# A change to a kernel

A Trainium2 kernel in raw Bass. Each change is traced through the code before it is run; then its result is given, and at the end why.

## The inputs

From the reference program:

~~~python
kernel_name = 'mk_flamingo_gated_d2_seqx_r4_afc3c6'
~~~

The reference program's inputs, by name, type and shape:

~~~text
x: float32 [32, 100, 256]
ctx_768: float32 [32, 361, 192]
mask_BxS2_bk0: bool [32, 361]
g_xattn: float32 [2]
g_ffn: float32 [2]
L0_xattn_Wq: float32 [256, 512]
L0_xattn_Wk: float32 [192, 512]
L0_xattn_Wv: float32 [192, 512]
L0_xattn_Wo: float32 [512, 256]
L0_xattn_bo: float32 [256]
L0_ffn_moe_router: float32 [256, 8]
L0_ffn_moe_w13: float32 [8, 256, 1024]
L0_ffn_moe_w2: float32 [8, 512, 256]
L1_xattn_ln_x_g: float32 [192]
L1_xattn_ln_x_b: float32 [192]
L1_xattn_ln_l_g: float32 [256]
L1_xattn_ln_l_b: float32 [256]
L1_xattn_qn_g: float32 [64]
L1_xattn_kn_g: float32 [64]
L1_xattn_Wq: float32 [256, 256]
L1_xattn_Wkv: float32 [512, 192]
L1_xattn_Wlkv: float32 [512, 256]
L1_xattn_Wo: float32 [256, 256]
L1_xattn_bo: float32 [256]
L1_ffn_Wg: float32 [16, 256]
L1_ffn_W1: float32 [16, 256, 256]
L1_ffn_b1: float32 [16, 256]
L1_ffn_W2: float32 [16, 256, 256]
L1_ffn_b2: float32 [16, 256]
L1_ffn_W3: float32 [16, 256, 256]
L1_ffn_b3: float32 [16, 256]
~~~

## The kernel

This version passes the check below. Parts that the changes do not touch are left out, as marked.

~~~python
from contextlib import ExitStack
import numpy as np
import concourse.bass as bass
from concourse import mybir
F32 = mybir.dt.float32
I32 = mybir.dt.int32
U32 = mybir.dt.uint32
U8 = mybir.dt.uint8
ALU = mybir.AluOpType
ACT = mybir.ActivationFunctionType
AX = mybir.AxisListType.X
B, N, D = 32, 100, 256
S, C = 361, 192
TOKENS = B * N
P = 128
SPARE = P
CH = 121
NCH = 3
SP = CH * NCH
# ... lines 20 to 26 stand in the diff
GROUPS, TOPG = 4, 2
ROUTE_SCALE = 2.5
LN_EPS = 1e-5
RMS_EPS = 1e-8
NEG = -1e30
def most_tiles(experts, top):
    return (TOKENS * top + experts * (P - 1)) // P
class Lane:
    def __init__(self, sem, events, step=1):
        self.sem, self.events, self.step = sem, list(events), step
        self.seen = 0
        assert len(set(self.events)) == len(self.events)
    def post(self, ins, event):
        assert self.events[self.seen % len(self.events)] == event, (self.sem, event, self.seen)
        self.seen += 1
        ins.then_inc(self.sem, self.step)
    def wait(self, eng, rnd, event):
        k = (self.events.index(event) + 1) * self.step
        value = rnd * (len(self.events) * self.step) + k
# ... lines 46 to 51 stand in the diff
    for engine, off, fn in steps:
        if engine == name:
# ... lines 54 to 67 left out
def build(nc, a, out):
    top = ExitStack()
    dram = {}
    for n, e, t in ((0, E0, most_tiles(E0, TOP0)), (1, E1, most_tiles(E1, TOP1))):
        rows = e * REGION + (t + 3) * P
        dram[f"table{n}"] = nc.dram_tensor(f"table{n}", (rows, 2), I32, kind="Internal").ap()
        dram[f"xn{n}"] = nc.dram_tensor(f"xn{n}", (TOKENS + SPARE, D), F32, kind="Internal").ap()
    dram["acc0"] = nc.dram_tensor("acc0", (TOKENS + SPARE, D), F32, kind="Internal").ap()
    dram["acc1"] = out
    def maker(stack):
        def sb(name, shape, dt=F32):
            return stack.enter_context(nc.sbuf_tensor(name, list(shape), dt))
        def ps(name, shape):
            return stack.enter_context(nc.psum_tensor(name, list(shape), F32))
        def lane(name, events, step=1):
            return Lane(stack.enter_context(nc.semaphore(name)), events, step)
        return sb, ps, lane
    with top:
        sb, ps, lane = maker(top)
        c = dict(
            settled=top.enter_context(nc.semaphore("settled")),
            ident=sb("ident", [P, P]), before=sb("before", [N, N]), ones=sb("ones", [N, N]),
# ... lines 90 to 95 left out
            wq1=sb("wq1", [P, 2, I1]), wkv1=sb("wkv1", [CK, 2, 2 * I1]), wlkv1=sb("wlkv1", [P, 2, 2 * I1]),
# ... lines 97 to 123 left out
def setup(nc, maker, a, dram, c):
    stack = ExitStack()
    with stack:
        sb, ps, lane = maker(stack)
# ... lines 128 to 132 left out
        st = lane("setup_stores", ["s"], 16)
        w_ready = c["w_ready"]
        with nc.Block() as block:
# ... lines 136 to 179 left out
                dve.post(v.tensor_tensor(c["qk_s"][:, :], c["qk_g"][:, 0:1], c["qk_g"][:, 1:2], ALU.mult), "c1")
                dve.wait(v, 0, "c1")
                v.tensor_scalar(c["qk_s"][:, :], c["qk_s"][:, :], DH ** -0.5, None, ALU.mult)
# ... lines 183 to 186 left out
            def _(s):
                pool.wait(s, 0, "i")
                for n in range(2):
# ... lines 190 to 196 left out
                    s.dma_start(dram[f"xn{n}"][TOKENS:TOKENS + SPARE], zero[:, :]).then_inc(st.sem, 16)
                    s.dma_start(dram[f"acc{n}"][TOKENS:TOKENS + SPARE], zero[:, :]).then_inc(st.sem, 16)
                    st.seen += 2
                s.wait_ge(w_ready.sem, 16 * c["w_loads"])
                act.post(s.activation(c["tg"][:, :], c["gates"][:, :], ACT.Tanh), "tg")
                s.wait_ge(st.sem, 16 * st.seen)
def attention(nc, maker, a, dram, c, layer):
    L0 = layer == 0
# ... lines 205 to 211 stand in the diff
    table, acc, xn_rows = dram[f"table{layer}"], dram[f"acc{layer}"], dram[f"xn{layer}"]
    ident, neghalf = c["ident"], c["neghalf"]
    L = str(layer)
    stack = ExitStack()
    with stack:
        sb, ps, lane = maker(stack)
        psS = ps("psS" + L, [P, 2, 512])
        psT = ps("psT" + L, [P, 2, 512])
        psO = ps("psO" + L, [P, 512])
# ... lines 221 to 223 left out
        xb = sb("xb" + L, [N, 2, D])
        st = sb("st" + L, [N, 6])
        mv = sb("mv" + L, [N, 2])
        rstd = sb("rstd" + L, [N, 2])
        xn = sb("xn_a" + L, [N, 2, D])
# ... lines 229 to 240 stand in the diff
        st1 = sb("st1" + L, [N, 6])
        mv1 = sb("mv1" + L, [N, 2])
# ... lines 243 to 255 left out
        slot = sb("slot" + L, [N, 2, TOP1, 2], I32)
        slot_w = slot[:, :, :, 1].bitcast(F32)
# ... lines 258 to 275 stand in the diff
            gtop = sb("gtop", [N, 8])
            gidx = sb("gidx", [N, 8], U32)
# ... lines 278 to 280 left out
        ld_x = lane("ld_x" + L, ["x"], 16)
        ld_c = lane("ld_c" + L, ["c"] if L0 else ["c0", "c1", "m"], 16)
# ... lines 283 to 317 stand in the diff
                   "sum", "rcp", "w2", "w3"])
        Y_dve = lane("Y_dve" + L, ["x1", "stat", "mv", "xm"] + router + ["tok", "slot", "hit", "pos", "posi"])
        Y_act = lane("Y_act" + L, ["xt", "e"])
        Y_pool = lane("Y_pool" + L, ["ve", "rstd"])
        def bank(par, use):
            j = uses.index(use)
            before = (uses[j - 2], 0) if j >= 2 else (uses[j - 2 + len(uses)], 1)
            return psJ[:, (par * len(uses) + j) % 2, :], before
# ... lines 326 to 333 stand in the diff
                ready(v, b)
                dve.post(v.bn_stats(stt[:, :], src), stat)
                dve.wait(v, b, stat)
# ... lines 337 to 350 left out
        def p_bias(steps, off, par):
            def g0(g, b):
                ld_x.wait(g, b, "x")
                Y_dve.wait(g, b - 2, "x1")
                P_pool.post(g.tensor_tensor(xb[:, par, :], x[:, par, :], bo[:, :], ALU.add), "xb")
            steps.append(("pool", off, g0))
# ... lines 357 to 363 stand in the diff
            ph = bank(par, use)[0]
            def pe(t, b):
                ld_c.wait(t, b, "c")
                free_bank(t, b, par, use)
                for k in range(2):
                    mm = t.matmul(ph[:, 0:SP], c["wk0"][:, k, m * P:(m + 1) * P], cT[:, par, k, :], start=k == 0, stop=k == 1)
                P_pe.post(mm, use)
            def ac(s, b):
                P_pe.wait(s, b, use)
                P_act.post(s.activation(kT[:, par, m, :], ph[:, 0:SP], ACT.Copy), use)
            steps += [("pe", off, pe), ("act", off, ac)]
        def p_v0(steps, off, par, ch):
            use = f"v{ch}"
            ph = bank(par, use)[0]
            def pe(t, b):
                free_bank(t, b, par, use)
                for k in range(2):
                    mm = t.matmul(ph[0:CH, :], cT[:, par, k, ch * CH:(ch + 1) * CH], c["wv0"][:, k, :], start=k == 0, stop=k == 1)
                P_pe.post(mm, use)
            def dv(v, b):
# ... lines 384 to 393 stand in the diff
                P_pe.post(mm, "xt")
# ... lines 395 to 400 stand in the diff
                for m in range(pairs):
                    for k in range(2):
                        mm = t.matmul(pq[:, m * N:(m + 1) * N], c["wq0"][:, k, m * P:(m + 1) * P], xT[:, k, :],
                                      start=k == 0, stop=k == 1)
                P_pe.post(mm, "q")
            def dv(v, b):
                P_pe.wait(v, b, "q")
                for half in range(2):
                    r = slice(half * DH, (half + 1) * DH)
# ... lines 410 to 458 stand in the diff
                ph = bank(par, "lt")[0]
                for k in range(2):
                    ins = s.activation(lT[:, k, :], ph[:, k * N:(k + 1) * N], ACT.Identity,
                                       bias=c["lt_b"][:, k:k + 1], scale=c["lt_g"][:, k:k + 1])
                P_act.post(ins, "lt")
# ... lines 464 to 470 stand in the diff
                        mm = t.transpose(ph[0:CK, j * CH:(j + 1) * CH], cn[:, par, j, k * CK:(k + 1) * CK], ident[0:CH, 0:CH])
                    P_pe.post(mm, f"ct{k}")
                def ac(s, b, k=k):
                    P_pe.wait(s, b, f"ct{k}")
                    ph = bank(par, f"ct{k}")[0]
                    P_act.post(s.activation(cTn[:, k, :], ph[0:CK, 0:SP], ACT.Identity,
# ... lines 477 to 554 stand in the diff
                if L0:
                    X_act.wait(t, b if p else b - 1, f"e{(hh - 2) % heads}")
                else:
                    X_dve.wait(t, b if p else b - 1, f"a{(hh - 2) % heads}")
                X_pe.post(t.matmul(psS[0:N, h, 0:keys], qz[:, par, hh, :], kT[:, par, p, :], start=True, stop=True), f"s{hh}")
            q2 = (2 * p) % 4
            def dv(v, b):
                if L0:
                    X_pe.wait(v, b, f"s{2 * p + 1}")
# ... lines 564 to 570 stand in the diff
                    settle(v, c)
                    X_dve.post(v.tensor_tensor_reduce(prob[:, hh, :], psS[0:N, h, 0:keys], mb[:, par, :], 1.0, -3e38,
                                                      ALU.add, ALU.max, nm[:, hh:hh + 1]), f"a{hh}")
                X_dve.wait(v, b, f"a{2 * p + 1}")
                X_dve.post(v.tensor_scalar(nm[:, q2:q2 + 2], nm[:, q2:q2 + 2], -1.0, None, ALU.mult), f"m{p}")
            def ac(s, b, h):
                hh = 2 * p + h
# ... lines 578 to 584 stand in the diff
                X_act.post(s.activation(dst, src, ACT.Exp, bias=nm[:, q:q + 1], accum_out=rs[:, q:q + 1]), f"e{hh}")
# ... lines 586 to 590 left out
        def x_norm(steps, off, par, p):
            q2 = (2 * p) % 4
            def dv(v, b):
                X_act.wait(v, b, f"e{2 * p + 1}")
                X_dve.post(v.reciprocal(rc[:, q2:q2 + 2], rs[:, q2:q2 + 2]), f"r{p}")
            def po(g, b):
                X_dve.wait(g, b, f"r{p}")
                settle(g, c)
                for h in range(2):
                    q = q2 + h
                    X_pool.post(g.tensor_scalar(prob[:, q, :], prob[:, q, :], rc[:, q:q + 1], 1.0, ALU.mult, ALU.mult),
# ... lines 602 to 641 stand in the diff
                for half in range(2):
                    r = slice(half * DH, (half + 1) * DH)
                    ins = s.activation(oT[r, p, :], psO[r, half * N:(half + 1) * N], ACT.Copy)
                X_act.post(ins, f"o{p}")
            steps += [("pe", off, pe), ("act", off, ac)]
        def y_out(steps, off, par):
# ... lines 648 to 653 left out
            def dv(v, b):
                Y_pe.wait(v, b, "wo")
                P_pool.wait(v, b, "xb")
                st_x.wait(v, b - 2, "xm")
                Y_dve.post(v.scalar_tensor_tensor(x1[:, par, :], psY[0:N, 0:D], tg_x, xb[:, par, :], ALU.mult, ALU.add), "x1")
# ... lines 659 to 671 stand in the diff
                for k in range(2):
                    mm = t.transpose(psY[:, k * N:(k + 1) * N], xm[:, par, k * P:(k + 1) * P], ident[0:N, 0:N])
                Y_pe.post(mm, "xt")
            def ac(s, b):
                Y_pe.wait(s, b, "xt")
                Y_act.post(s.activation(xmT[:, :, :], psY[:, 0:2 * N].rearrange("p (k n) -> p k n", k=2), ACT.Copy), "xt")
            steps += [("pe", off, pe), ("act", off, ac)]
        def y_route(steps, off, par):
            def pe(t, b):
                Y_act.wait(t, b, "xt")
                for k in range(2):
                    mm = t.matmul(psY[0:N, 0:experts_n], xmT[:, k, :], wr[:, k, :], start=k == 0, stop=k == 1)
                Y_pe.post(mm, "lg")
# ... lines 685 to 734 left out
                seq(v, b, v.tensor_reduce(tmp[:, 0:1], top_v[:, 0:topk], AX, ALU.add), "sum")
# ... lines 736 to 744 left out
        def y_dispatch(steps, off, par):
            def pe(t, b):
                Y_dve.wait(t, b, "cho")
                t.matmul(psY[0:N, 0:experts_n], c["before"][:, :], chosen[:, 0:experts_n], start=True, stop=True)
                Y_pe.post(t.matmul(psY[0:N, 2 * E1:2 * E1 + experts_n], c["ones"][:, :], chosen[:, 0:experts_n],
                                   start=True, stop=True, skip_group_check=True), "rk")
            def dv(v, b):
# ... lines 752 to 764 left out
                Y_dve.wait(v, b, "pos")
                Y_dve.post(v.tensor_copy(pos[:, par, 0:topk], pos_f[:, 0:topk]), "posi")
            def po(g, b):
                Y_dve.wait(g, b, "posi")
                st_s.wait(g, b - 1, f"k{topk - 1}")
                settle(g, c)
                for k in range(topk):
# ... lines 772 to 836 stand in the diff
        with nc.Block() as block:
# ... lines 838 to 876 stand in the diff
                v.memset(prob[:, :, :], 0.0)
                for e in range(experts_n):
                    v.memset(c["base"][:, e:e + 1], float(e * REGION))
                if L0:
                    v.memset(cT[:, :, :, :], 0.0)
# ... lines 882 to 891 stand in the diff
            def _(t):
                init.wait(t, 0, "i")
                rounds("pe", t)
            @block.gpsimd
            def _(g):
# ... lines 897 to 904 stand in the diff
    E, topk, F = (E0, TOP0, F0) if L0 else (E1, TOP1, F1)
    NT = most_tiles(E, topk)
    table, acc, xn_rows = dram[f"table{layer}"], dram[f"acc{layer}"], dram[f"xn{layer}"]
    ident = c["ident"]
# ... lines 909 to 911 left out
    KF = F // P
# ... lines 913 to 916 left out
        sb, ps, lane = maker(stack)
# ... lines 918 to 1084 left out
        def rounds(name, eng):
            run_rounds(name, eng, prologue(), iteration, epilogue(), NT, 4, head, 0)
# ... lines 1087 to 1117 left out
                seq(v.scalar_tensor_tensor(tf[:, 1, :], tf[:, 0, :], float(REGION), tf[:, 2, :], ALU.mult, ALU.add), "row")
# ... lines 1119 to 1169 left out
    args = {n: nc.dram_tensor(f"in_{n}", v.shape, _mybir.dt.from_np(v.dtype), kind="ExternalInput").ap()
            for n, v in laid.items()}
# ... lines 1172 to 1175 left out
~~~

## The check

Each version is built for the chip and then run in the instruction-level simulator with its race detector on. The run must end, and the outputs must be finite and agree with the reference within bounds. A version can fail by a data race, a semaphore race, a deadlock, NaN or inf, wrong values, a read of memory that it has not written, or a refusal by the build. The simulator fills memory that was never written with NaN and refuses most reads of bytes that still belong to an earlier tile. The race detector takes semaphore waits and drains, with what follows from them, as order. Queue order serves between TensorE's matmuls and transposes, except in the row-tile case below; on another engine it does not order a compute instruction's write after an earlier compute instruction's read, whatever the distance. It also counts as data races, when nothing orders them, two engines on one PSUM bank and 32-partition quadrant, reads included; two matmuls from different row tiles of one tiling mode into one bank and quadrant; and two Pool instructions in which different Q7 cores both read or both write the same 16 partitions, the cores being counted from each operand's start partition. A wait on an engine's compute instruction covers its earlier compute instructions. Most reads of SBUF or PSUM bytes last written under another tensor's name are refused, padding included.

## Change 1, to the kernel above

~~~diff
--- before.py
+++ after.py
@@ -20,7 +20,7 @@
 CK = 96
 H0, H1, DH = 8, 4, 64
 I0, I1 = H0 * DH, H1 * DH
-K1 = SP + N
+K1 = SP + CH
 REGION = TOKENS
 E0, TOP0, F0 = 8, 2, 512
 E1, TOP1, F1 = 16, 4, 256
@@ -46,6 +46,14 @@
         if isinstance(value, int) and value <= 0:
             return
         eng.wait_ge(self.sem, value)
+class Group:
+    def __init__(self, lanes):
+        self.lanes = lanes
+        self.of = {e: l for l in lanes for e in l.events}
+    def post(self, ins, event):
+        self.of[event].post(ins, event)
+    def wait(self, eng, rnd, event):
+        self.of[event].wait(eng, rnd, event)
 def settle(eng, c):
     eng.sem_inc(c["settled"], 1)
 def emit(steps, name, eng, base):
@@ -205,7 +213,7 @@
     heads = H0 if L0 else H1
     pairs = heads // 2
     keys = SP if L0 else K1
-    chunks = [CH] * NCH if L0 else [CH] * NCH + [N]
+    nch = NCH if L0 else NCH + 1
     experts_n, topk = (E0, TOP0) if L0 else (E1, TOP1)
     tg_x, tg_f = c["tg"][0:N, layer:layer + 1], c["tg"][0:N, 2 + layer:3 + layer]
     wo, wr, bo = c[f"wo{layer}"], c[f"wr{layer}"], c[f"bo{layer}"]
@@ -229,12 +237,16 @@
         xT = sb("xT" + L, [P, 2, N])
         qz = sb("qz" + L, [P, 2, heads, N])
         kT = sb("kT" + L, [P, 2, pairs, keys])
-        vv = sb("vv" + L, [CH, 2, len(chunks), heads * DH])
+        if L0:
+            vv = sb("vv0", [CH, 2, NCH, I0])
+        else:
+            kv = sb("kv", [CH, 2, NCH + 2, 2 * I1])
+            vv = kv[:, :, 0:nch, I1:2 * I1]
         prob = sb("prob" + L, [N, 4, keys])
         nm = sb("nm" + L, [N, 4])
         rs = sb("rs" + L, [N, 4])
         rc = sb("rc" + L, [N, 4])
-        pT = sb("pT" + L, [CH, 2, len(chunks), 2 * N])
+        pT = sb("pT" + L, [CH, 2, 2, nch, N])
         oT = sb("oT" + L, [P, pairs, N])
         x1 = sb("x1" + L, [N, 2, D])
         xm = sb("xm" + L, [N, 2, D])
@@ -258,18 +270,16 @@
         if L0:
             cT = sb("cT" + L, [CK, 2, 2, SP])
         else:
-            xl = sb("xl", [N, D])
+            cn = ctx = sb("ctx", [CH, 2, NCH, C])
+            xl = sb("xl", [N, 2, D])
             lT = xT
-            ctx = sb("ctx", [CH, 2, NCH, C])
             cst = sb("cst", [CH, NCH, 6])
             cmv = sb("cmv", [CH, NCH, 2])
             crs = sb("crs", [CH, 2, NCH])
-            cn = sb("cn", [CH, 2, NCH, C])
             cTn = sb("cTn", [CK, 2, SP])
-            sq = sb("sq", [CH, 2, I1])
-            ss = sb("ss", [CH, 5, H1])
-            rk = sb("rk", [CH, 5, H1])
-            kn = sb("kn", [CH, 2, I1])
+            sq = sb("sq", [CH, NCH + 2, I1])
+            ss = sb("ss", [CH, NCH + 2, H1])
+            rk = sb("rk", [CH, NCH + 2, H1])
             m8 = sb("m8", [N, 2, S], U8)
             mb = sb("mb", [N, 2, K1])
             gmax = sb("gmax", [N, 8])
@@ -283,35 +293,29 @@
         st_x = lane("st_x" + L, ["x1", "xm"], 16)
         st_s = lane("st_s" + L, ["k%d" % k for k in range(topk)], 16)
         init = lane("init" + L, ["i"])
-        evac_v = "act"
+        def group(name, *stages):
+            return Group([lane(f"{name}_{k}{L}", events) for k, events in enumerate(stages)])
+        each_pair, each_head = range(pairs), range(heads)
         if L0:
-            uses = ["k0", "k1", "k2", "k3", "v0", "v1", "v2", "xt", "q"]
+            N_dve, N_pool = lane("N_dve0", ["stat", "mv", "xn"]), lane("N_pool0", ["ve", "rstd"])
+            uses = ["xt", "k0", "k1", "q", "k2", "k3", "v0", "v1", "v2"]
             owner = dict(k0="act", k1="act", k2="act", k3="act", v0="dve", v1="dve", v2="dve", xt="act", q="dve")
-            P_dve = lane("P_dve" + L, ["stat", "mv", "xn", "v0", "v1", "v2", "q"])
-            P_act = lane("P_act" + L, ["k0", "k1", "k2", "k3", "xt"])
-            P_pool = lane("P_pool" + L, ["ve", "rstd", "xb"])
-            P_pe = lane("P_pe" + L, uses)
+            P_pool = lane("P_pool0", ["xb"])
         else:
-            uses = ["lt", "ct0", "ct1", "q", "kv0", "qt", "kv1", "kt0", "kv2", "kt1", "kv3", "kt2", "kt3"]
-            owner = {u: "dve" for u in uses} | dict(lt="act", ct0="act", ct1="act")
-            P_dve = lane("P_dve" + L, [
-                "stat", "mv", "xn", "stat2", "mv2", "xl", "cstat", "cmv", "cn",
-                "ssq", "q", "ss0", "kv0", "qt", "ss1", "kv1", "kt0", "ss2", "kv2", "kt1", "ss3", "kv3", "kt2", "kt3"])
-            P_act = lane("P_act" + L, ["lt", "ct0", "ct1", "sqq", "sq0", "v0", "sq1", "v1", "sq2", "v2", "sq3", "v3"])
-            P_pool = lane("P_pool" + L, ["ve", "rstd", "ve2", "rstd2", "cve", "crs", "mb", "xb"] +
-                          [f"{w}{j}" for j in "q0123" for w in ("ms", "rk")])
-            P_pe = lane("P_pe" + L, uses)
-        X_pe = lane("X_pe" + L, sum([[f"s{2 * p}", f"s{2 * p + 1}"] + ([f"o{p - 1}"] if p else []) +
-                                     [f"t{2 * p}", f"t{2 * p + 1}"] for p in range(pairs)], []) + [f"o{pairs - 1}"])
-        if L0:
-            X_dve = lane("X_dve" + L, sum([[f"m{p}", f"r{p}", f"t{2 * p}", f"t{2 * p + 1}"] for p in range(pairs)], []))
-        else:
-            X_dve = lane("X_dve" + L, sum([[f"a{2 * p}", f"a{2 * p + 1}", f"m{p}", f"r{p}", f"t{2 * p}", f"t{2 * p + 1}"]
-                                           for p in range(pairs)], []))
-        X_act = lane("X_act" + L, sum([[f"e{2 * p}", f"e{2 * p + 1}"] + ([f"o{p - 1}"] if p else []) +
-                                       ([f"t{2 * p}", f"t{2 * p + 1}"] if not L0 else [])
-                                       for p in range(pairs)], []) + [f"o{pairs - 1}"])
-        X_pool = lane("X_pool" + L, [f"n{h}" for h in range(heads)])
+            N_dve = lane("N_dve1", ["stat", "mv", "xn", "stat2", "mv2", "xl", "cstat", "cmv", "cn"])
+            N_pool = lane("N_pool1", ["ve", "rstd", "ve2", "rstd2", "cve", "crs", "mb"])
+            uses = ["lt", "ct0", "ct1", "q", "kv0", "kv1", "kv2", "kv3", "qt", "kt0", "kt1"]
+            owner = {u: "act" for u in uses} | dict(qt="dve")
+            P_pool = lane("P_pool1", ["xb", "ms", "rk"])
+        P_pe = lane("P_pe" + L, uses)
+        P_dve = lane("P_dve" + L, [u for u in uses if owner[u] == "dve"] if L0 else ["ss", "kn", "qt"])
+        acts = [u for u in uses if owner[u] == "act"]
+        P_act = lane("P_act" + L, acts if L0 else acts[:-2] + ["sq"] + acts[-2:])
+        X_pe = group("X_pe", [f"s{h}" for h in each_head], [f"t{p}" for p in each_pair], [f"o{p}" for p in each_pair])
+        X_dve = group("X_dve", sum([([] if L0 else [f"a{2 * p}", f"a{2 * p + 1}"]) + [f"m{p}"] for p in each_pair], []),
+                      [f"r{p}" for p in each_pair], [f"t{p}" for p in each_pair])
+        X_act = group("X_act", [f"e{h}" for h in each_head], [f"o{p}" for p in each_pair])
+        X_pool = lane("X_pool" + L, [f"n{h}" for h in each_head])
         Y_pe = lane("Y_pe" + L, ["wo", "xt", "lg", "rk"])
         router = (["lg", "top", "idx", "idf", "hot", "cho", "d", "w0", "w1", "w2", "w3"] if L0 else
                   ["s0", "s1", "gm", "gt", "gi", "gf", "gh", "go", "gk", "msk", "top", "idx", "idf", "hot", "cho",
@@ -326,8 +330,6 @@
         def free_bank(eng, b, par, use):
             prev, back = bank(par, use)[1]
             (P_act if owner[prev] == "act" else P_dve).wait(eng, b - back, prev)
-            if prev.startswith("kv"):
-                P_act.wait(eng, b - back, "v" + prev[2:])
         def layer_norm(add, src, dst, stt, mvt, rst, dve, pool, names, ready, free=None):
             stat, mvn, ve, rn, done = names
             def d1(v, b):
@@ -357,7 +359,7 @@
         def p_norm0(steps, off, par):
             def add(e, fn):
                 steps.append((e, off, fn))
-            layer_norm(add, x[:, par, :], xn[:, par, :], st, mv, rstd, P_dve, P_pool,
+            layer_norm(add, x[:, par, :], xn[:, par, :], st, mv, rstd, N_dve, N_pool,
                        ("stat", "mv", "ve", "rstd", "xn"), lambda v, b: ld_x.wait(v, b, "x"))
         def p_k0(steps, off, par, m):
             use = f"k{m}"
@@ -384,10 +386,10 @@
                 P_pe.wait(v, b, use)
                 P_dve.post(v.tensor_copy(vv[:, par, ch, :], ph[0:CH, :]), use)
             steps += [("pe", off, pe), ("dve", off, dv)]
-        def p_q0(steps, off, par):
-            ph, pq = bank(par, "xt")[0], bank(par, "q")[0]
+        def p_xt0(steps, off, par):
+            ph = bank(par, "xt")[0]
             def pe1(t, b):
-                P_dve.wait(t, b, "xn")
+                N_dve.wait(t, b, "xn")
                 free_bank(t, b, par, "xt")
                 for k in range(2):
                     mm = t.transpose(ph[:, k * N:(k + 1) * N], xn[:, par, k * P:(k + 1) * P], ident[0:N, 0:N])
@@ -395,6 +397,9 @@
             def ac(s, b):
                 P_pe.wait(s, b, "xt")
                 P_act.post(s.activation(xT[:, :, :], ph[:, 0:2 * N].rearrange("p (k n) -> p k n", k=2), ACT.Copy), "xt")
+            steps += [("pe", off, pe1), ("act", off, ac)]
+        def p_q0(steps, off, par):
+            pq = bank(par, "q")[0]
             def pe2(t, b):
                 P_act.wait(t, b, "xt")
                 free_bank(t, b, par, "q")
@@ -410,49 +415,47 @@
                     ins = v.tensor_scalar(qz[r, par, half:heads:2, :], pq[r, 0:pairs * N].rearrange("p (m n) -> p m n", m=pairs),
                                           DH ** -0.5, None, ALU.mult)
                 P_dve.post(ins, "q")
-            steps += [("pe", off, pe1), ("act", off, ac), ("pe", off, pe2), ("dve", off, dv)]
+            steps += [("pe", off, pe2), ("dve", off, dv)]
         def p_norm1(steps, off, par):
             def add(e, fn):
                 steps.append((e, off, fn))
-            layer_norm(add, x[:, par, :], xn[:, par, :], st, mv, rstd, P_dve, P_pool,
+            layer_norm(add, x[:, par, :], xn[:, par, :], st, mv, rstd, N_dve, N_pool,
                        ("stat", "mv", "ve", "rstd", "xn"), lambda v, b: ld_x.wait(v, b, "x"))
-            layer_norm(add, xn[:, par, :], xl[:, :], st, mv, rstd, P_dve, P_pool,
-                       ("stat2", "mv2", "ve2", "rstd2", "xl"), lambda v, b: P_dve.wait(v, b, "xn"),
-                       lambda v, b: P_pe.wait(v, b - 1, "lt"))
+            layer_norm(add, xn[:, par, :], xl[:, par, :], st, mv, rstd, N_dve, N_pool,
+                       ("stat2", "mv2", "ve2", "rstd2", "xl"), lambda v, b: N_dve.wait(v, b, "xn"))
             def d1(v, b):
                 ld_c.wait(v, b, "m")
                 for j in range(NCH):
                     ins = v.bn_stats(cst[:, j, :], ctx[:, par, j, :])
-                P_dve.post(ins, "cstat")
-                P_dve.wait(v, b, "cstat")
+                N_dve.post(ins, "cstat")
+                N_dve.wait(v, b, "cstat")
                 settle(v, c)
                 for j in range(NCH):
                     ins = v.bn_aggr(cmv[:, j, :], cst[:, j, :])
-                P_dve.post(ins, "cmv")
+                N_dve.post(ins, "cmv")
             def g1(g, b):
-                P_dve.wait(g, b, "cmv")
+                N_dve.wait(g, b, "cmv")
                 settle(g, c)
-                P_pool.post(g.tensor_scalar(crs[:, 0, :], cmv[:, :, 1], LN_EPS, 1.0, ALU.add, ALU.mult), "cve")
-                P_pool.wait(g, b, "cve")
-                P_pool.post(g.tensor_tensor(crs[:, 1, :], crs[:, 0, :], neghalf[0:CH, 0:NCH], ALU.pow), "crs")
+                N_pool.post(g.tensor_scalar(crs[:, 0, :], cmv[:, :, 1], LN_EPS, 1.0, ALU.add, ALU.mult), "cve")
+                N_pool.wait(g, b, "cve")
+                N_pool.post(g.tensor_tensor(crs[:, 1, :], crs[:, 0, :], neghalf[0:CH, 0:NCH], ALU.pow), "crs")
                 X_dve.wait(g, b - 2, f"a{heads - 1}")
                 settle(g, c)
-                P_pool.post(g.tensor_scalar(mb[:, par, 0:S], m8[:, par, :], -NEG, NEG, ALU.mult, ALU.add), "mb")
+                N_pool.post(g.tensor_scalar(mb[:, par, 0:S], m8[:, par, :], -NEG, NEG, ALU.mult, ALU.add), "mb")
             def d2(v, b):
-                P_pool.wait(v, b, "crs")
-                P_pe.wait(v, b - 2, "ct1")
+                N_pool.wait(v, b, "crs")
                 for j in range(NCH):
                     ins = v.tensor_scalar(cn[:, par, j, :], ctx[:, par, j, :], cmv[:, j, 0:1], crs[:, 1, j:j + 1],
                                           ALU.subtract, ALU.mult)
-                P_dve.post(ins, "cn")
+                N_dve.post(ins, "cn")
             add("dve", d1), add("pool", g1), add("dve", d2)
         def p_t1(steps, off, par):
             def pe(t, b):
-                P_dve.wait(t, b, "xl")
+                N_dve.wait(t, b, "xl")
                 free_bank(t, b, par, "lt")
                 ph = bank(par, "lt")[0]
                 for k in range(2):
-                    mm = t.transpose(ph[:, k * N:(k + 1) * N], xl[:, k * P:(k + 1) * P], ident[0:N, 0:N])
+                    mm = t.transpose(ph[:, k * N:(k + 1) * N], xl[:, par, k * P:(k + 1) * P], ident[0:N, 0:N])
                 P_pe.post(mm, "lt")
             def ac(s, b):
                 P_pe.wait(s, b, "lt")
@@ -464,7 +467,7 @@
             steps += [("pe", off, pe), ("act", off, ac)]
             for k in range(2):
                 def pe(t, b, k=k):
-                    P_dve.wait(t, b, "cn")
+                    N_dve.wait(t, b, "cn")
                     free_bank(t, b, par, f"ct{k}")
                     ph = bank(par, f"ct{k}")[0]
                     for j in range(NCH):
@@ -477,78 +480,81 @@
                                             bias=c["cx_b"][:, k:k + 1], scale=c["cx_g"][:, k:k + 1]), f"ct{k}")
                 steps += [("pe", off, pe), ("act", off, ac)]
         def p_qkv1(steps, off, par, j):
-            use = "q" if j == "q" else f"kv{j}"
+            use = "q" if j == nch else f"kv{j}"
             ph = bank(par, use)[0]
-            rows = N if j in ("q", 3) else CH
-            row = 4 if j == "q" else j
-            nbuf = 0 if j == "q" else (j + 1) % 2
+            latents = j >= NCH
+            rows, cols = N if latents else CH, I1 if j == nch else 2 * I1
+            wt = c["wq1"] if j == nch else c["wlkv1"] if latents else c["wkv1"]
             def pe(t, b):
                 free_bank(t, b, par, use)
-                P_act.wait(t, b, "lt" if j in ("q", 3) else "ct1")
+                P_act.wait(t, b, "lt" if latents else "ct1")
                 for k in range(2):
-                    if j == "q":
-                        mm = t.matmul(ph[0:rows, 0:I1], lT[:, k, :], c["wq1"][:, k, :], start=k == 0, stop=k == 1)
-                    elif j == 3:
-                        mm = t.matmul(ph[0:rows, :], lT[:, k, :], c["wlkv1"][:, k, :], start=k == 0, stop=k == 1)
-                    else:
-                        mm = t.matmul(ph[0:rows, :], cTn[:, k, j * CH:(j + 1) * CH], c["wkv1"][:, k, :], start=k == 0, stop=k == 1)
+                    lhs = lT[:, k, :] if latents else cTn[:, k, j * CH:(j + 1) * CH]
+                    mm = t.matmul(ph[0:rows, 0:cols], lhs, wt[:, k, :], start=k == 0, stop=k == 1)
                 P_pe.post(mm, use)
             def ac(s, b):
                 P_pe.wait(s, b, use)
-                if j in (1, 2, 3):
-                    P_dve.wait(s, b, {1: "ssq", 2: "ss0", 3: "ss1"}[j])
-                P_act.post(s.activation(sq[0:rows, nbuf, :], ph[0:rows, 0:I1], ACT.Square), f"sq{j}")
-                if j != "q":
-                    P_act.post(s.activation(vv[0:rows, par, j, :], ph[0:rows, I1:2 * I1], ACT.Copy), f"v{j}")
+                P_act.post(s.activation(kv[0:rows, par, j, 0:cols], ph[0:rows, 0:cols], ACT.Copy), use)
+            steps += [("pe", off, pe), ("act", off, ac)]
+        def p_rms(steps, off, par):
+            qk = kv[:, par, :, 0:I1]
+            last = "kv3"
+            def ac(s, b):
+                P_act.wait(s, b, last)
+                P_dve.wait(s, b - 1, "ss")
+                P_act.post(s.activation(sq[:, :, :], qk, ACT.Square), "sq")
             def d1(v, b):
-                P_act.wait(v, b, f"sq{j}")
-                P_dve.post(v.tensor_reduce(ss[0:rows, row, :], sq[0:rows, nbuf, :].rearrange("p (h d) -> p h d", h=H1),
-                                           AX, ALU.add), f"ss{j}")
+                P_act.wait(v, b, "sq")
+                P_dve.post(v.tensor_reduce(ss[:, :, :], sq[:, :, :].rearrange("p j (h d) -> p j h d", h=H1), AX, ALU.add), "ss")
             def g1(g, b):
-                P_dve.wait(g, b, f"ss{j}")
+                P_dve.wait(g, b, "ss")
                 settle(g, c)
-                P_pool.post(g.tensor_scalar(rk[0:rows, row, :], ss[0:rows, row, :], 1.0 / DH, RMS_EPS ** 2,
-                                            ALU.mult, ALU.max), f"ms{j}")
-                P_pool.wait(g, b, f"ms{j}")
-                P_pool.post(g.tensor_tensor(rk[0:rows, row, :], rk[0:rows, row, :], neghalf[0:rows, 0:H1], ALU.pow), f"rk{j}")
+                P_pool.post(g.tensor_scalar(rk[:, :, :], ss[:, :, :], 1.0 / DH, RMS_EPS ** 2, ALU.mult, ALU.max), "ms")
+                P_pool.wait(g, b, "ms")
+                P_pool.post(g.tensor_tensor(rk[:, :, :], rk[:, :, :], neghalf[0:CH, 0:1].unsqueeze(2).to_broadcast([CH, nch + 1, H1]),
+                                            ALU.pow), "rk")
             def d2(v, b):
-                P_pool.wait(v, b, f"rk{j}")
-                if j != "q":
-                    P_act.wait(v, b, f"v{j}")
-                P_pe.wait(v, b if j != "q" and j >= 1 else b - 1, {"q": "kt3", 0: "kt2", 1: "qt", 2: "kt0", 3: "kt1"}[j])
-                scale = rk[0:rows, row, :].unsqueeze(2).to_broadcast([rows, H1, DH])
-                P_dve.post(v.tensor_tensor(kn[0:rows, nbuf, :].rearrange("p (h d) -> p h d", h=H1),
-                                           ph[0:rows, 0:I1].rearrange("p (h d) -> p h d", h=H1), scale, ALU.mult), use)
-            steps += [("pe", off, pe), ("act", off, ac), ("dve", off, d1), ("pool", off, g1), ("dve", off, d2)]
-        def p_qkt1(steps, off, par, j):
-            use = "qt" if j == "q" else f"kt{j}"
-            ph = bank(par, use)[0]
-            rows = N if j in ("q", 3) else CH
-            nbuf = 0 if j == "q" else (j + 1) % 2
-            def pe(t, b):
-                P_dve.wait(t, b, "q" if j == "q" else f"kv{j}")
-                free_bank(t, b, par, use)
+                P_pool.wait(v, b, "rk")
+                rows = qk.rearrange("p j (h d) -> p j h d", h=H1)
+                scale = rk[:, :, :].unsqueeze(3).to_broadcast([CH, nch + 1, H1, DH])
+                P_dve.post(v.tensor_tensor(rows, rows, scale, ALU.mult), "kn")
+            steps += [("act", off, ac), ("dve", off, d1), ("pool", off, g1), ("dve", off, d2)]
+        def p_qkt1(steps, off, par):
+            def peq(t, b):
+                P_dve.wait(t, b, "kn")
+                free_bank(t, b, par, "qt")
+                ph = bank(par, "qt")[0]
                 for k in range(2):
-                    mm = t.transpose(ph[:, k * rows:(k + 1) * rows], kn[0:rows, nbuf, k * P:(k + 1) * P], ident[0:rows, 0:rows])
-                P_pe.post(mm, use)
-            def dv(v, b):
-                P_pe.wait(v, b, use)
-                src = ph[:, 0:2 * rows].rearrange("p (k n) -> p k n", k=2)
-                if j == "q":
-                    for half in range(2):
-                        r = slice(half * DH, (half + 1) * DH)
-                        ins = v.tensor_scalar(qz[r, par, half:heads:2, :], src[r], c["qk_s"][r, 0:1], None, ALU.mult)
-                else:
-                    ins = v.tensor_copy(kT[:, par, :, j * CH:j * CH + rows], src)
-                P_dve.post(ins, use)
-            steps += [("pe", off, pe), ("dve", off, dv)]
+                    mm = t.transpose(ph[:, k * N:(k + 1) * N], kv[0:N, par, nch, k * P:(k + 1) * P], ident[0:N, 0:N])
+                P_pe.post(mm, "qt")
+            def dvq(v, b):
+                P_pe.wait(v, b, "qt")
+                src = bank(par, "qt")[0][:, 0:2 * N].rearrange("p (k n) -> p k n", k=2)
+                for half in range(2):
+                    r = slice(half * DH, (half + 1) * DH)
+                    ins = v.tensor_scalar(qz[r, par, half:heads:2, :], src[r], c["qk_s"][r, 0:1], None, ALU.mult)
+                P_dve.post(ins, "qt")
+            steps += [("pe", off, peq), ("dve", off, dvq)]
+            for k in range(2):
+                def pe(t, b, k=k):
+                    free_bank(t, b, par, f"kt{k}")
+                    ph = bank(par, f"kt{k}")[0]
+                    for j in range(nch):
+                        mm = t.transpose(ph[:, j * CH:(j + 1) * CH], kv[:, par, j, k * P:(k + 1) * P], ident[0:CH, 0:CH])
+                    P_pe.post(mm, f"kt{k}")
+                def ac(s, b, k=k):
+                    P_pe.wait(s, b, f"kt{k}")
+                    P_act.post(s.activation(kT[:, par, k, :], bank(par, f"kt{k}")[0][:, 0:keys], ACT.Copy), f"kt{k}")
+                steps += [("pe", off, pe), ("act", off, ac)]
         def x_scores(steps, off, par, p):
             def pe(t, b, h):
                 if p == 0 and h == 0:
                     if L0:
                         P_dve.wait(t, b, "q")
                     else:
-                        P_dve.wait(t, b, "kt3")
+                        P_dve.wait(t, b, "qt")
+                if not L0 and h == 0:
+                    P_act.wait(t, b, f"kt{p}")
                 if L0:
                     P_act.wait(t, b, f"k{p}")
                 hh = 2 * p + h
@@ -564,7 +570,7 @@
                     X_dve.post(v.tensor_reduce(nm[:, q2:q2 + 2], psS[0:N, :, 0:S], AX, ALU.max, negate=True), f"m{p}")
                     return
                 if p == 0:
-                    P_pool.wait(v, b, "mb")
+                    N_pool.wait(v, b, "mb")
                 for h in range(2):
                     hh = 2 * p + h
                     X_pe.wait(v, b, f"s{hh}")
@@ -578,7 +584,7 @@
                 q = hh % 4
                 X_dve.wait(s, b, f"m{p}")
                 if L0:
-                    X_pe.wait(s, b if hh >= 4 else b - 1, f"t{(hh - 4) % heads}")
+                    X_pe.wait(s, b if hh >= 4 else b - 1, f"t{(hh - 4) % heads // 2}")
                     src, dst = psS[0:N, h, 0:S], prob[:, q, 0:S]
                 else:
                     src = dst = prob[:, q, :]
@@ -602,40 +608,32 @@
                                 f"n{2 * p + h}")
             steps += [("dve", off, dv), ("pool", off, po)]
         def x_transpose(steps, off, par, p):
-            for h in range(2):
-                hh = 2 * p + h
-                q = hh % 4
-                def pe(t, b, h=h, hh=hh, q=q):
-                    X_pool.wait(t, b, f"n{hh}")
-                    X_dve.wait(t, b if p else b - 1, f"t{(hh - 2) % heads}")
-                    if not L0:
-                        X_act.wait(t, b if p else b - 1, f"t{(hh - 2) % heads}")
-                    for j, rows in enumerate(chunks):
-                        mm = t.transpose(psT[0:rows, h, j * N:(j + 1) * N], prob[:, q, j * CH:j * CH + rows], ident[0:N, 0:N])
-                    X_pe.post(mm, f"t{hh}")
-                def dv(v, b, h=h, hh=hh):
-                    X_pe.wait(v, b, f"t{hh}")
-                    X_dve.post(v.tensor_copy(pT[:, p % 2, 0:NCH, h * N:(h + 1) * N],
-                                             psT[0:CH, h, 0:NCH * N].rearrange("p (j n) -> p j n", j=NCH)), f"t{hh}")
-                def ac(s, b, h=h, hh=hh):
-                    X_dve.wait(s, b, f"t{hh}")
-                    X_act.post(s.activation(pT[0:N, p % 2, NCH, h * N:(h + 1) * N], psT[0:N, h, NCH * N:(NCH + 1) * N],
-                                            ACT.Copy), f"t{hh}")
-                steps += [("pe", off, pe), ("dve", off, dv)] + ([] if L0 else [("act", off, ac)])
+            def pe(t, b):
+                for h in range(2):
+                    X_pool.wait(t, b, f"n{2 * p + h}")
+                    if h == 0:
+                        X_dve.wait(t, b if p else b - 1, f"t{(p - 1) % pairs}")
+                    for j in range(nch):
+                        mm = t.transpose(psT[0:CH, h, j * N:(j + 1) * N], prob[:, (2 * p + h) % 4, j * CH:(j + 1) * CH],
+                                         ident[0:N, 0:N])
+                X_pe.post(mm, f"t{p}")
+            def dv(v, b):
+                X_pe.wait(v, b, f"t{p}")
+                X_dve.post(v.tensor_copy(pT[:, p % 2, :, :, :], psT[0:CH, :, 0:nch * N].rearrange("p h (j n) -> p h j n", j=nch)),
+                           f"t{p}")
+            steps += [("pe", off, pe), ("dve", off, dv)]
         def x_values(steps, off, par, p):
             def pe(t, b):
-                X_dve.wait(t, b, f"t{2 * p + 1}")
-                if not L0:
-                    X_act.wait(t, b, f"t{2 * p + 1}")
+                X_dve.wait(t, b, f"t{p}")
                 if p == 0:
                     if L0:
                         P_dve.wait(t, b, "v2")
                     else:
-                        P_act.wait(t, b, "v3")
+                        P_act.wait(t, b, "kv3")
                 X_act.wait(t, b if p else b - 1, f"o{(p - 1) % pairs}")
-                for j, rows in enumerate(chunks):
-                    mm = t.matmul(psO[:, 0:2 * N], vv[0:rows, par, j, p * P:(p + 1) * P], pT[0:rows, p % 2, j, :],
-                                  start=j == 0, stop=j == len(chunks) - 1)
+                for j in range(nch):
+                    mm = t.matmul(psO[:, 0:2 * N], vv[:, par, j, p * P:(p + 1) * P], pT[:, p % 2, :, j, :],
+                                  start=j == 0, stop=j == nch - 1)
                 X_pe.post(mm, f"o{p}")
             def ac(s, b):
                 X_pe.wait(s, b, f"o{p}")
@@ -659,13 +657,16 @@
             steps += [("pe", off, pe), ("dve", off, dv)]
             layer_norm(lambda e, fn: steps.append((e, off, fn)), x1[:, par, :], xm[:, par, :], st1, mv1, rstd1, Y_dve, Y_pool,
                        ("stat", "mv", "ve", "rstd", "xm"), lambda v, b: Y_dve.wait(v, b, "x1"))
+        def y_store(steps, off, par):
             def store(s, b):
                 st_x.wait(s, b - 1, "xm")
                 Y_dve.wait(s, b, "x1")
+                settle(s, c)
                 s.dma_start(acc[0:TOKENS].rearrange("(b n) d -> b n d", n=N)[b], x1[:, par, :]).then_inc(st_x.sem, 16)
                 Y_dve.wait(s, b, "xm")
+                settle(s, c)
                 s.dma_start(xn_rows[0:TOKENS].rearrange("(b n) d -> b n d", n=N)[b], xm[:, par, :]).then_inc(st_x.sem, 16)
-            steps.append(("act", off, store))
+            steps.append(("sp", off, store))
         def y_transpose(steps, off, par):
             def pe(t, b):
                 Y_dve.wait(t, b, "xm")
@@ -772,65 +773,119 @@
                     g.indirect_dma_start(table, bass.IndirectOffsetOnAxis(pos[:, par, k:k + 1], 0), slot[:, par, k, :], None)\
                         .then_inc(st_s.sem, 16)
             steps += [("pe", off, pe), ("dve", off, dv), ("pool", off, po)]
+        def load_x(steps, off, par):
+            def sp(s, b):
+                P_pool.wait(s, b - 2, "xb")
+                N_dve.wait(s, b - 2, "xn")
+                ld_x.wait(s, b - 1, "x")
+                settle(s, c)
+                src = a["x"][b] if L0 else dram["acc0"][0:TOKENS].rearrange("(b n) d -> b n d", n=N)[b]
+                s.dma_start(x[:, par, :], src).then_inc(ld_x.sem, 16)
+            steps.append(("sp", off, sp))
+        def load_c(steps, off, par):
+            def sp(s, b):
+                if L0:
+                    P_pe.wait(s, b - 2, "v2")
+                    ld_c.wait(s, b - 1, "c")
+                    settle(s, c)
+                    s.dma_start(cT[:, par, :, 0:S], a["ctxT"][b].rearrange("(k p) s -> p k s", p=CK)).then_inc(ld_c.sem, 16)
+                    return
+                P_pe.wait(s, b - 2, "ct1")
+                settle(s, c)
+                N_pool.wait(s, b - 2, "mb")
+                ld_c.wait(s, b - 1, "m")
+                settle(s, c)
+                rows = a["ctx_768"][b]
+                s.dma_start(ctx[:, par, 0:2, :], rows[0:2 * CH].rearrange("(j p) c -> p j c", p=CH)).then_inc(ld_c.sem, 16)
+                s.dma_start(ctx[0:S - 2 * CH, par, 2, :], rows[2 * CH:S]).then_inc(ld_c.sem, 16)
+                s.dma_start(m8[:, par, :], a["mask"][b].partition_broadcast(N)).then_inc(ld_c.sem, 16)
+            steps.append(("sp", off, sp))
         def project(steps, off, par, part):
-            if L0:
-                {0: lambda: (p_k0(steps, off, par, 0), p_k0(steps, off, par, 1)),
-                 1: lambda: (p_norm0(steps, off, par), p_bias(steps, off, par), p_k0(steps, off, par, 2), p_k0(steps, off, par, 3)),
-                 2: lambda: (p_v0(steps, off, par, 0), p_v0(steps, off, par, 1)),
-                 3: lambda: p_v0(steps, off, par, 2),
-                 4: lambda: p_q0(steps, off, par)}[part]()
-            else:
-                {0: lambda: (p_bias(steps, off, par), p_t1(steps, off, par), p_qkv1(steps, off, par, "q"), p_qkv1(steps, off, par, 0)),
-                 1: lambda: (p_qkt1(steps, off, par, "q"), p_qkv1(steps, off, par, 1), p_qkt1(steps, off, par, 0),
-                             p_qkv1(steps, off, par, 2)),
-                 2: lambda: (p_qkt1(steps, off, par, 1), p_qkv1(steps, off, par, 3)),
-                 3: lambda: (p_qkt1(steps, off, par, 2), p_qkt1(steps, off, par, 3))}[part]()
+            for f, *args in ([[(p_bias,), (p_xt0,), (p_k0, 0), (p_k0, 1)], [(p_q0,)], [(p_k0, 2), (p_k0, 3), (p_v0, 0)],
+                              [(p_v0, 1), (p_v0, 2)]] if L0 else
+                             [[(p_bias,), (p_t1,), (p_qkv1, nch)] + [(p_qkv1, j) for j in range(nch)] + [(p_rms,)],
+                              [(p_qkt1,)]])[part]:
+                f(steps, off, par, *args)
+        p_norm = p_norm0 if L0 else p_norm1
         def prologue():
             steps = []
-            if not L0:
-                p_norm1(steps, 0, 0)
-            for part in range(5 if L0 else 4):
+            for b in range(3):
+                load_x(steps, b, b % 2)
+                load_c(steps, b, b % 2)
+            p_norm(steps, 0, 0)
+            for part in range(pairs):
                 project(steps, 0, 0, part)
-            if not L0:
-                p_norm1(steps, 1, 1)
+            x_scores(steps, 0, 0, 0)
+            p_norm(steps, 1, 1)
             return steps
         def iteration(i, par):
             par %= 2
-            nxt, prv = i is None or i + 1 < B, i is None or i > 0
-            nx2 = i is None or i + 2 < B
+            nxt, nx2, nx3 = (i is None or i + k < B for k in (1, 2, 3))
+            prv = i is None or i > 0
             steps = []
-            for p in range(pairs):
-                x_scores(steps, 0, par, p)
-                if p == 0 and prv:
-                    y_out(steps, -1, 1 - par)
-                if p:
-                    x_values(steps, 0, par, p - 1)
+            def last(fn):
+                if prv:
+                    fn(steps, -1, 1 - par)
+            def scores(p):
+                if p < pairs:
+                    x_scores(steps, 0, par, p)
+                elif nxt:
+                    x_scores(steps, 1, 1 - par, 0)
+            def values(p):
+                if p >= 0:
+                    x_values(steps, 0, par, p)
+                elif prv:
+                    x_values(steps, -1, 1 - par, pairs - 1)
+            if nx3:
+                load_x(steps, 3, 1 - par)
+            if L0:
+                for p in range(pairs):
+                    x_norm(steps, 0, par, p)
+                    if nxt:
+                        project(steps, 1, 1 - par, p)
+                    if p == 1:
+                        last(y_out)
+                    if p == 3:
+                        last(y_transpose)
+                    scores(p + 1)
+                    if p == 3:
+                        last(y_route)
+                    values(p - 1)
+                    x_transpose(steps, 0, par, p)
+                    if p == 2 and nx2:
+                        p_norm(steps, 2, par)
+                last(y_dispatch)
+            else:
+                x_norm(steps, 0, par, 0)
                 if nxt:
-                    project(steps, 1, 1 - par, p)
-                x_norm(steps, 0, par, p)
-                x_transpose(steps, 0, par, p)
-                if L0 and p == 2 and prv:
-                    y_transpose(steps, -1, 1 - par)
-                if L0 and p == 3 and prv:
-                    y_route(steps, -1, 1 - par)
-                if not L0 and p == 0 and prv:
-                    y_transpose(steps, -1, 1 - par)
-                if not L0 and p == 1 and prv:
-                    y_route(steps, -1, 1 - par)
-            if nxt:
-                project(steps, 1, 1 - par, pairs)
-            x_values(steps, 0, par, pairs - 1)
-            if not L0 and nxt:
-                project(steps, 1, 1 - par, 3)
-            if prv:
-                y_dispatch(steps, -1, 1 - par)
-            if not L0 and nx2:
-                p_norm1(steps, 2, par)
+                    project(steps, 1, 1 - par, 0)
+                scores(1)
+                values(-1)
+                x_transpose(steps, 0, par, 0)
+                last(y_out)
+                x_norm(steps, 0, par, 1)
+                values(0)
+                last(y_transpose)
+                if nxt:
+                    project(steps, 1, 1 - par, 1)
+                x_transpose(steps, 0, par, 1)
+                scores(2)
+                last(y_route)
+                if nx2:
+                    p_norm(steps, 2, par)
+                last(y_dispatch)
+            last(y_store)
+            if nx3:
+                load_c(steps, 3, 1 - par)
+            if i == B - 3:
+                steps.append(("sp", 0, lambda s, b: c.update({f"n_w{layer}": load_expert_weights(s, a, c, layer)})))
             return steps
         def epilogue():
             steps = []
-            for f in (y_out, y_transpose, y_route, y_dispatch):
-                f(steps, -1, (B - 1) % 2)
+            last = (B - 1) % 2
+            x_values(steps, -1, last, pairs - 1)
+            for f in (y_out, y_store, y_transpose, y_route, y_dispatch):
+                f(steps, -1, last)
             return steps
         def rounds(name, eng):
             run_rounds(name, eng, prologue(), iteration, epilogue(), B, 2, 3, 3)
@@ -838,39 +893,12 @@
             @block.sync
             def _(s):
                 init.wait(s, 0, "i")
-                def load(b, par):
-                    P_pool.wait(s, b - 2, "xb")
-                    P_dve.wait(s, b - 2, "xn")
-                    ld_x.wait(s, b - 1, "x")
-                    settle(s, c)
-                    src = a["x"][b] if L0 else dram["acc0"][0:TOKENS].rearrange("(b n) d -> b n d", n=N)[b]
-                    s.dma_start(x[:, par, :], src).then_inc(ld_x.sem, 16)
-                    if L0:
-                        P_pe.wait(s, b - 2, "v2")
-                        ld_c.wait(s, b - 1, "c")
-                        settle(s, c)
-                        s.dma_start(cT[:, par, :, 0:S], a["ctxT"][b].rearrange("(k p) s -> p k s", p=CK)).then_inc(ld_c.sem, 16)
-                    else:
-                        P_dve.wait(s, b - 2, "cn")
-                        settle(s, c)
-                        P_pool.wait(s, b - 2, "mb")
-                        ld_c.wait(s, b - 1, "m")
-                        settle(s, c)
-                        rows = a["ctx_768"][b]
-                        s.dma_start(ctx[:, par, 0:2, :], rows[0:2 * CH].rearrange("(j p) c -> p j c", p=CH)).then_inc(ld_c.sem, 16)
-                        s.dma_start(ctx[0:S - 2 * CH, par, 2, :], rows[2 * CH:S]).then_inc(ld_c.sem, 16)
-                        s.dma_start(m8[:, par, :], a["mask"][b].partition_broadcast(N)).then_inc(ld_c.sem, 16)
-                load(0, 0)
-                load(1, 1)
-                c[f"n_w{layer}"] = load_expert_weights(s, a, c, layer)
-                with s.Fori(2, B - 1, 2) as b:
-                    load(b, 0)
-                    load(b + 1, 1)
+                rounds("sp", s)
+                s.wait_ge(st_x.sem, B * 32)
             @block.scalar
             def _(s):
                 init.wait(s, 0, "i")
                 rounds("act", s)
-                s.wait_ge(st_x.sem, B * 32)
             @block.vector
             def _(v):
                 v.memset(qz[:, :, :, :], 0.0)
@@ -882,10 +910,11 @@
                 else:
                     v.memset(ctx[:, :, :, :], 0.0)
                     v.memset(mb[:, :, S:SP], NEG)
-                    v.memset(mb[:, :, SP:K1], 0.0)
+                    v.memset(mb[:, :, SP:SP + N], 0.0)
+                    v.memset(mb[:, :, SP + N:K1], NEG)
                     v.memset(gmax[:, :], -1.0)
                     v.tensor_scalar(c["token"][:, :], c["token"][:, :], float(-TOKENS), None, ALU.add)
-                init.post(v.memset(vv[:, :, :, :], 0.0), "i")
+                init.post(v.memset((vv if L0 else kv)[:, :, :, :], 0.0), "i")
                 init.wait(v, 0, "i")
                 rounds("dve", v)
             @block.tensor
@@ -897,8 +926,9 @@
                 init.wait(g, 0, "i")
                 rounds("pool", g)
                 g.wait_ge(st_s.sem, B * topk * 16)
-        for l in (P_dve, P_act, P_pool, P_pe, X_pe, X_dve, X_act, X_pool, Y_pe, Y_dve, Y_act, Y_pool):
-            assert l.seen % len(l.events) == 0
+        for l in (N_dve, N_pool, P_dve, P_act, P_pool, P_pe, X_pool, Y_pe, Y_dve, Y_act, Y_pool,
+                  *X_pe.lanes, *X_dve.lanes, *X_act.lanes):
+            assert l.seen % len(l.events) == 0, l.events
 def experts(nc, maker, a, dram, c, layer):
     L0 = layer == 0
     L = str(layer)
~~~

### Trace

1. The diff in order.
 - K1 becomes 363+121=484. `Group` is added. `chunks` becomes `nch` (3 or 4).
 - In layer 1, K and V share `kv` [121,2,5,512], with `vv` a view of columns 256:512. `pT` is reshaped, `cn` aliases `ctx`, `xl` gets two parities, and `sq`/`ss`/`rk` widen.
 - Lanes split into N_*, P_* and grouped X_*, and `uses` is reordered.
 - The projection of layer 1 becomes `p_qkv1` (Act copies), `p_rms` (in place) and `p_qkt1`.
 - Transposes and values take whole pairs. Stores and loads move to steps of SP.
 - `iteration` is reordered so that scores run one pair ahead and the last values run one iteration late. The memsets cover the padding.

2. Shapes. Layer 1 scores take 484 fp32 columns, `psT` takes 4*100=400, and a `kt` bank takes 4*121=484, all at most 512. `kT` has two pairs, matching `kT[:, par, k, :]`. Rows 100..120 of the latent chunks are never written by Act. Does `p_rms` read unwritten bytes there? `init.post(v.memset((vv if L0 else kv)...` zeroes all of `kv`. The scale for such rows is (1e-16)^-0.5=1e8, and 0*1e8 stays 0. Padding keys get `mb` NEG. This closes.

3. `cn = ctx`. The zero rows 119 and 120 of chunk 2 normalise to (0-0)*rstd=0. The reload waits for `P_pe.wait(s, b - 2, "ct1")`, behind both the DVE write and the PE read. Closed.

4. Lane orders. Layer 0 projects xt,k0,k1 / q / k2,k3,v0 / v1,v2, which equals `uses`. Layer 1 P_act posts lt,ct0,ct1,q,kv0..kv3,sq,kt0,kt1, eleven events, which equals its list. Both lists of uses have odd length (9 and 11), so the parity change flips banks consistently. For example `lt` (j=0) at par 1 takes bank 11%2=1, and its predecessor `kt0` at par 0 takes 9%2=1. Owners match: `kt1` waits for `qt` on P_dve. Closed.

5. Layer 0 buffers under the new order. Values of batch i-1 pair 3 come after project part 0, which writes only `xT` and `kT`; `vv` is written in parts 2 and 3, behind those matmuls, and DVE waits for P_pe. `pT[p%2]` is rewritten after `X_pe.wait(t{p})`, which covers the values of p-1 and earlier. `oT[0]` is rewritten after `y_out` on PE. `prob` in layer 0 is guarded by the `t` wait. No fault shows.

6. Layer 1, the same question: what does project part 0 write ahead of `values(-1)`? The order is `x_norm(0)`, `project(steps, 1, 1 - par, 0)`, `scores(1)`, `values(-1)`. Take i=1, par=1. Project is for batch 2 and parity 0: `P_act.post(s.activation(kv[0:rows, par, j, 0:cols], ...` writes columns 0:512 of `kv[:,0,0..3]`, the V half included. Then `values(-1)` is batch 0, pair 1, parity 0: `t.matmul(psO..., vv[:, par, j, p * P:(p + 1) * P], ...)` reads `kv[:,0,0..3,384:512]`. The slot still holds live V of batch 0 when it is overwritten.

7. Is the Act write at least held back or ordered? Act waits only for `P_pe.wait(s, b, use)`, a matmul issued before the values matmuls, so that wait does not cover them. From the PE side, P_act counts 11 per round. For batch 2, kv1 is 22+6=28, kv2 29 and kv3 30. PE's kv3 matmul waits in `free_bank` for kv1, value 28. `scores(1)` waits for X_dve of batch 1 and for `kt1` of round 1, value 22. `values(-1)` waits for X_dve `t1` of batch 0 and X_act `o0` of batch 0, both past. Nothing reaches 29 or 30. The Act writes of kv2 and kv3 (V half) and the PE reads of chunks 2 and 3 are unordered: a data race on SBUF. Chunks 0 and 1 are ordered, but carry batch 2's V, a wrong value besides.

8. Can PE really reach that read? Its scores of pair 1 need `a0`,`a1` of batch 1, posted in the previous iteration, and `kt1` of batch 1, posted there too. The project matmuls need `xl`, `cn` of batch 2, produced by `p_norm` in iteration 0, and Act copies that run freely. So yes.

9. A second place: Pool in project part 0. `p_bias` on Pool does `Y_dve.wait(g, b - 2, "x1")`, which for batch 2 is x1 of batch 0, posted by `last(y_out)` in the same iteration 1. Behind it on Pool stands `g1` of `p_rms`, which posts `rk`. DVE's `d2` does `P_pool.wait(v, b, "rk")` and stands in front of `y_out`'s DVE step. DVE waits for rk(2), rk(2) stands behind the bias, and the bias waits for x1(0), which stands behind `d2`. That is a cycle, so layer 1 would hang in iteration 1. In layer 0, DVE's steps in the projection have no Pool wait, so no cycle forms there.

10. Which is met first? The hang stops DVE at `d2` of batch 2 and Pool at the bias. PE still runs through project 0, `scores(1)` and `values(-1)`, none of which depends on those stalled steps, and Act runs its copies. The conflicting accesses of step 7 therefore both execute before the simulator could run dry. The Trainium skill's architecture page says engines are parallel processors that synchronise only through semaphores, so the absence of a wait is decisive.

11. Remaining places. The load at i+3 waits for `xb` and `xn` of i+1. The first `values(-1)` at i=0 is skipped by `prv`. The bodies of `run_rounds` and `load_expert_weights` are left out and nothing above leans on them beyond step order within an engine.

12. Forecast: the race on `kv` in layer 1, iteration 1, holds on every schedule and comes before the certain deadlock of step 9. The wrong V data would come after those. A data race is the expected first report, the hang the alternative.

Verdict before the run: it fails with a data race (chance of passing: 3 in 100).

### Result

The version failed with a data race.

~~~text
RaceCondition: Single-core race (core 0)
WRITE(kv) without proper synchronization with prior op READ(kv) which is PE instruction #3401, but this WRITE is only synchronized with PE instructions through #3394.
Prior Instruction I-7394 :  PE Matmult out=[dt.float32@psO1_set:[[512, 128], [1, 200]]] in=[dt.float32@pT1_set+1000:[[1600, 121], [400, 2], [1, 100]], dt.float32@kv_set+1408:[[5120, 121], [1, 128]]] start_tensor_calc=False stop_tensor_calc=False tile_size=(128, 128) tile_position=(0, 0) 
Current Instruction I-5533 : ACT Activation wait:S[P_pe1]>=29 out=[dt.float32@kv_set+1024:[[5120, 121], [1, 512]]] in=[dt.float32@psJ1_set:[[1024, 121], [1, 512]], 0, 1, 0] func=ActivationFunctionType.Copy  update:S[P_act1]++1
~~~

## Trying a fix

Steps 6, 7 and 9 hold. `S[P_pe1]>=29` is batch 2's `kv2`; its Act write at `kv_set+1024` meets #3401's read at 1408, past #3394. Both `values(-1)` and `last(y_out)` must precede `project`: one order cures the V overwrite and the Pool/DVE cycle.

~~~diff
--- before.py
+++ after.py
@@ -858,10 +858,10 @@
             else:
                 x_norm(steps, 0, par, 0)
+                values(-1)
+                last(y_out)
                 if nxt:
                     project(steps, 1, 1 - par, 0)
                 scores(1)
-                values(-1)
                 x_transpose(steps, 0, par, 0)
-                last(y_out)
                 x_norm(steps, 0, par, 1)
                 values(0)
~~~

Each Act copy into `kv` waits for a projection matmul that now stands behind the old values on PE, so all chunks are ordered. `x1` of batch i-1 now precedes `d2` on DVE, which breaks the Pool cycle. Event counts and space stay as they were. `values(0)` still follows `y_out`, so `oT` is safe. The remaining risk is a later layer 1 fault that the early stop hid, or a wait in the left-out lines of `y_out`. Chance of passing: 85 in 100.

The patched version passed the check.

The pass confirms that the patched order leaves no race and no hang; it was not run on a chip. It cures both faults and gives up issuing the projection ahead of the old values and `y_out`. "must precede `project`" is too strong for `last(y_out)`: `p_bias` could instead move behind `y_out`, so that `rk` no longer stands behind the bias on Pool, with the events of `P_pool1` put in the new order, since `post` asserts it. It is too strong for `values(-1)` as well: against `project`, that need only precede the matmuls of `kv0` to `kv3`, because nothing earlier in `project` writes V, as long as `last(y_out)` still stands behind `values(-1)`. Neither move was tested alone.

## Why change 1 failed

A wait on an engine's compute instruction covers it and that engine's earlier compute instructions, as the check states. In the order that failed, no other wait orders an Act copy into a V half behind the slot's last V read, so there the copy is safe only when the matmul it awaits is issued after that read. Before the change, `x_values(steps, 0, par, pairs - 1)` stood in each batch's own iteration, so the next refill of that parity came after it on PE. The Trainium skill's TensorE page says MATMULs start and complete in program order.

The second rule: an engine must not wait for a result that stands, on another engine, behind a wait that its own later steps have to satisfy.

A chip would be harmed too. PE waits for `kv1` (P_act 28) before its `kv3` matmul, so chunks 0 and 1 already hold batch 2's V when read, and nothing orders chunks 2 and 3.

The trace in hindsight. Steps 6 and 7 decided it: the overwritten slot, the values 28, 29 and 30, and the uncovered read. The result confirms the unordered chunk 2 and the race arriving before any hang.

Step 5 is false where it says that project part 0 "writes only `xT` and `kT`". In layer 0 that part also holds `p_bias`, which writes `xb`; its wait for `x1` of b-2 guards it. Step 1 is false where it says that `ss` and `rk` widen: both held five rows before, and NCH + 2 is also five, so only `sq` of those three grows, from two rows to five.

The deadlock of step 9 was never seen in a run, since the race ended the first one, but the printed lines support it. The patched version lacks the cycle: `last(y_out)` now stands ahead of `project`, so the DVE step that posts `x1` comes before `d2`.

To carry over. When a stage's last consumer is moved into the next iteration of a double-buffered pipeline, check that it is issued before the producer refilling the same parity, and that the producer's waits cover that consumer, by naming it or, for a compute instruction, a later compute instruction of its engine, or through a chain of waits. Check too that no engine waits for a result that stands behind a step needing that engine's later work.
